# Two-layer cross-attention with residual adds and split-precision products

A Trainium2 kernel in raw Bass, and a series of changes to it. Each change is traced through the code, then its result is given.

Layer 0 runs as a twelve-step pipeline in which TensorE makes scores, VectorE and GpSimd build the softmax and ScalarE takes the exponentials, while the steps also carry the first projections of layer 1. Projected keys and queries of layer 1 are cut into three bf16 parts by ScalarE, VectorE and GpSimd, stored to DRAM scratch by the sync queue and reloaded as stacked operands in `KS` and `QS`. A tail of eighteen projections follows, and behind most of them TensorE issues some of the 44 score blocks whose row maxima VectorE reduces ahead of the main loop. The main loop and a last group behind it cover ten groups of four heads, with scores and value products in PSUM, exponentials in `probs` and the next group's maxima interleaved. Semaphores order all engines, and PSUM banks are reused according to tables computed in Python such as `AHEAD_BANK` and `BANK_BEFORE`.

## The inputs

The reference program's inputs, by name, type and shape:

~~~text
x: float32 [2, 512, 320]
ctx_768: float32 [2, 1024, 192]
L0_xattn_w_q: float32 [320, 320]
L0_xattn_w_k: float32 [192, 320]
L0_xattn_w_v: float32 [192, 320]
L0_xattn_w_k_dis: float32 [192, 320]
L0_xattn_w_v_dis: float32 [192, 320]
L0_xattn_w_out: float32 [320, 320]
L0_xattn_b_out: float32 [320]
L1_xattn_Wq: float32 [320, 320]
L1_xattn_Wk: float32 [192, 320]
L1_xattn_Wv: float32 [192, 320]
L1_xattn_Wo: float32 [320, 320]
L1_xattn_bo: float32 [320]
~~~

## The kernel

This version passes the check below. Parts that the changes do not touch are left out, as marked.

~~~python
import concourse.bass as bass
import numpy as np
from concourse import mybir
from contextlib import ExitStack
ALU = mybir.AluOpType
ACT = mybir.ActivationFunctionType
AX = mybir.AxisListType
F32 = mybir.dt.float32
BF16 = mybir.dt.bfloat16
F32R = mybir.dt.float32r
def two_layer_cross_attention(nc, x, ctx_768, w_q0, w_k0, w_v0, w_kd0, w_vd0, w_out0, b_out0,
                              w_q1, w_k1, w_v1, w_o1, b_o1, out):
    B, SQ, DM = x.shape
    SK, DC = ctx_768.shape[1:]
    P = 128
    NT = B * SQ // P
    TB = NT // B
    NKT = SK // P
    H0, D0, NS, TOK = 8, 40, 3, 16
    SETS = (0, SK - TOK, TOK)
    KEY0 = NS * TOK
    COL0 = H0 * KEY0
    H1, D1, GH = 20, 16, 4
    GW = GH * D1
    GB = H1 // GH
    NG = B * GB
    CH = [(0, 128), (128, 128), (256, 64)]
    CC = [(0, 128), (128, 64)]
    HC = [(0, 3), (3, 3), (6, 2)]
    NPAIR = [(0, 0), (0, 1), (0, 2), (1, 0), (1, 1), (2, 0)]
    STK = len(NPAIR) * D1
    PB = 3
    BUF = 3
    LEAD = 12
    UNITS = GH * TB * 2
    MAX_BANK = [[0, 1, 0], [1, 0, 7, 1], [0, 7, 1, 0, 7], [1, 0, 7, 1], [0, 7, 1, 0], [1, 0, 1], [0, 1, 7, 0, 1], [7, 0, 1, 7]]
    PLACE = [sum(len(m) for m in MAX_BANK[:kt]) for kt in range(NKT)]
    KT_LEAD = PLACE.index(UNITS - LEAD)
    BANK_AT = sum(MAX_BANK, [])
    assert len(BANK_AT) == UNITS
    FREED_BY = []
    for at in range(UNITS):
        FREED_BY.append(next(d for d in range(1, UNITS + 1) if BANK_AT[at - d] == BANK_AT[at]))
    TAIL_BANK = (0, 1, 3, 4)
    k_parts = nc.dram_tensor("k_parts", [3, B * DM, SK], BF16, kind="Internal").ap()
    q_parts = nc.dram_tensor("q_parts", [3, B * DM, SQ], BF16, kind="Internal").ap()
    with ExitStack() as ctx:
        def sb(name, shape, dt=F32):
            return ctx.enter_context(nc.sbuf_tensor(name, shape, dt))
        def passing(*tensors):
            with ExitStack() as place:
                return [place.enter_context(nc.sbuf_tensor(name, shape, F32)) for name, shape in tensors]
        def sem(name):
            return ctx.enter_context(nc.semaphore(name))
# ... lines 55 to 83 left out
        U = sb("U", [P, B, 3, DM])
# ... lines 85 to 93 left out
        KS = sb("KS", [P, BUF, GH, SK], BF16)
        QS = sb("QS", [P, BUF, GH, SQ], BF16)
        q0T = QS[:, :, :, :].rearrange("p a b c -> p (a b c)").bitcast(F32).rearrange(
            "p (c t) -> p c t", c=3)
        V = sb("V", [P, NG, NKT, GW])
        VS = sb("VS", [P, BUF, NKT, GH, 2 * D1])
# ... lines 100 to 115 left out
        ps = ctx.enter_context(nc.psum_tensor("ps", [P, 8, 512], F32))
# ... lines 117 to 126 left out
        kv0_mm, k0bd_made, v0bd_made = sem("kv0_mm"), sem("k0bd_made"), sem("v0bd_made")
        u_mm, u_copied = sem("u_mm"), sem("u_copied")
        s0_mm, max0_done, sub0_done = sem("s0_mm"), sem("max0_done"), sem("sub0_done")
        exp0_done, sum0_done, rec0_done, norm0_done = sem("exp0_done"), sem("sum0_done"), sem("rec0_done"), sem("norm0_done")
        pT_mm, pT_copied = sem("pT_mm"), sem("pT_copied")
        xb_done, x1_mm, x1_added = sem("xb_done"), sem("x1_mm"), sem("x1_added")
        x1T_mm, x1T_copied, x1b_done = sem("x1T_mm"), sem("x1T_copied"), sem("x1b_done")
        cT_low, x1T_low, w_high, w_low = sem("cT_low"), sem("x1T_low"), sem("w_high"), sem("w_low")
        proj_mm, v_copied = sem("proj_mm"), sem("v_copied")
        hi_done, rest_done, mid_done, lo_done = sem("hi_done"), sem("rest_done"), sem("mid_done"), sem("lo_done")
        stored = [sem(f"stored{k}") for k in range(B * 9)]
        stack_in = [sem(f"stack_in{j}") for j in range(BUF)]
        v_staged, max_mm, max_done = sem("v_staged"), sem("max_mm"), sem("max_done")
        neg_made, neg_step, neg_done, mT_mm, turned_read, m_in = sem("neg_made"), sem("neg_step"), sem("neg_done"), sem("mT_mm"), sem("turned_read"), sem("m_in")
        s_mm, exp_done, pv_mm = sem("s_mm"), sem("exp_done"), sem("pv_mm")
        o_copied, oT_mm, o_rec_done, o_norm = sem("o_copied"), sem("oT_mm"), sem("o_rec_done"), sem("o_norm")
        fT_mm, fT_copied, fT_low, fin_mm, fin_added, out_done = sem("fT_mm"), sem("fT_copied"), sem("fT_low"), sem("fin_mm"), sem("fin_added"), sem("out_done")
        k_units = [[("k", b, c, h) for c in range(3) for h in range(2)] for b in range(B)]
        v_units = [[("v", b, t) for t in range(NKT)] for b in range(B)]
        q_units = [[("q", b, c) for c in range(3)] for b in range(B)]
        STEPS = NT + 4
        k0, k1, v0 = k_units[0], k_units[1], v_units[0]
        plan = [k0[0:1] + v0[0:1], k0[1:2] + v0[1:2], k0[2:3] + v0[2:3], k0[3:4], k0[4:5], k0[5:6], [], [], q_units[0], v0[3:4] + k1[0:1], v0[4:5], v0[5:6]]
        assert len(plan) == STEPS
        late = v0[6:] + k1[1:] + q_units[1] + v_units[1]
        ahead_units = [(0, u) for u in range(UNITS)] + [(1, u) for u in range(LEAD)]
        in_step = {STEPS - 2: 0, STEPS - 1: 3}
        step_units, done = {}, 0
        for step, count in in_step.items():
            step_units[step] = ahead_units[done:done + count]
            done += count
        AHEAD_BANK = [n % 2 for n in range(done)] + [TAIL_BANK[n % len(TAIL_BANK)] for n in range(len(ahead_units) - done)]
        BANK_BEFORE = [max([m for m in range(n) if AHEAD_BANK[m] == AHEAD_BANK[n]], default=None) for n in range(len(ahead_units))]
        tail = []
        for n, u in enumerate(late):
            count = {"k": 2, "q": 4, "v": 3}[u[0]]
            tail.append((u, ahead_units[done:done + count]))
            done += count
        assert done >= len(ahead_units)
        TURN = 2 + next(n for n, (_, units) in enumerate(tail) if (0, UNITS - 1) in units)
        assert TURN < len(tail)
        f_tail = sum(len(step) for step in plan)
        order = [u for step in plan for u in step] + late
        split_no = {u: k for k, u in enumerate(u for u in order if u[0] != "v")}
        PROJ = (5, 6, 7)
        block = ctx.enter_context(nc.Block())
        def group_index(g):
            return g if isinstance(g, int) else g.with_bounds(min_val=0, max_val=NG - 1)
        def xT_bank(u):
            return u if u < 3 else u + 1
        def q0_bank(w):
            return (w + 3 if w < 3 else w + 6) % 4
        split_weights = [(wq0, wq0h, wq0l, 2, wq0_in), (wk1, wk1h, wk1l, 1, wk1_in), (wv1, wv1h, wv1l, 1, wv1_in), (wq1, wq1h, wq1l, 2, wq1_in),
                         (wo1, wo1h, wo1l, 2, wo1_in)]
        def products(w_cols, wh, wl, x_cols, xh, xl):
            whole = wh.shape[1] - 1
            rows = CH[2][1]
            pairs = []
            for k in range(whole):
                pairs += [(wh[:, k, w_cols], xh[:, k, x_cols]), (wh[:, k, w_cols], xl[:, k, x_cols]), (wl[:, k, w_cols], xh[:, k, x_cols])]
            pairs += [(wh[:, whole, w_cols], xh[:, whole, x_cols]), (wl[0:rows, whole, w_cols], xh[0:rows, whole, x_cols])]
            return [(a.bitcast(F32R), b.bitcast(F32R)) for a, b in pairs]
        def outputs_over_sums(g, o):
            dst = attn[:, :, bass.ds(group_index(g), 1), :].rearrange("p q o (h d) -> p q (o h) d", d=D1)
            o = o.rearrange("p (m c) -> p m c", c=2 * D1)[:, :, 0:D1].rearrange("p (q h) d -> p q h d", q=TB)
            return dst, o, o_rec[:, :].rearrange("p (q h) -> p q h", q=TB).unsqueeze(3).to_broadcast([P, TB, GH, D1])
        def load_weight(eng, dst, w, rows, s):
            whole, rest = w.shape[0] // rows, w.shape[0] % rows
            eng.dma_start(dst[0:rows, 0:whole, :], w[0:whole * rows, :].rearrange("(c p) n -> p c n", p=rows)).then_inc(s, 16)
            eng.dma_start(dst[0:rest, whole, :], w[whole * rows:, :]).then_inc(s, 16)
        @block.sync
        def _(sp):
# ... lines 199 to 207 left out
            load_weight(sp, wo1, w_o1, P, wo1_in)
            def store(u):
                k = split_no[u]
                sp.wait_ge(lo_done, k + 1)
                r = k % PB
                if u[0] == "q":
                    r0, n = CH[u[2]]
                    dst = q_parts[:, u[1] * DM + r0:u[1] * DM + r0 + n, :].rearrange("a r n -> r a n")
                    sp.dma_start(dst, parts[0:n, r, :, :]).then_inc(stored[k], 16)
                else:
                    r0, n = CH[u[2]]
                    dst = k_parts[:, u[1] * DM + r0:u[1] * DM + r0 + n, u[3] * 512:u[3] * 512 + 512].rearrange("a r n -> r a n")
                    sp.dma_start(dst, parts[0:n, r, :, :]).then_inc(stored[k], 16)
            def load(g, j, stack, scratch, parts_of):
                for n, a in enumerate(parts_of):
                    v = scratch[a, bass.ds(group_index(g) * GW, GW), :].rearrange("(h d) n -> d h n", d=D1)
                    sp.dma_start(stack[n * D1:n * D1 + D1, j, :, :], v).then_inc(stack_in[j], 16)
            def load_k(g, j):
                load(g, j, KS, k_parts, [pk for _, pk in NPAIR])
            def load_q(g, j):
                load(g, j, QS, q_parts, [pq for pq, _ in NPAIR])
            def scratch_written(units):
                for u in units:
                    sp.wait_ge(stored[split_no[u]], 16)
            for u in k_units[0]:
                store(u)
            scratch_written(k_units[0])
            load_k(0, 0)
            load_k(1, 1)
            store(q_units[0][0])
            store(q_units[0][1])
            scratch_written(q_units[0][0:1])
            sp.wait_ge(s0_mm, NT)
            load_q(0, 0)
            for u in q_units[0][2:]:
                store(u)
            for n, u in enumerate(k_units[1] + q_units[1]):
                if n == PB:
                    load_q(1, 1)
                store(u)
            scratch_written(q_units[0][1:] + k_units[1] + q_units[1])
            def max_rows(g, j):
                sp.wait_ge(turned_read, 2 * g if not isinstance(g, int) or g else 1)
                sp.dma_start(QS[STK:STK + 3, j, :, :], mT[:, :]).then_inc(m_in, 16)
            max_rows(0, 0)
            with sp.Fori(0, NG // BUF) as i:
                for j in range(BUF):
                    g = i * BUF + j
                    if j < BUF - 1:
                        sp.wait_ge(s_mm, g * 16 + 1)
# ... lines 258 to 265 left out
            for t in range(NT):
                sp.wait_ge(fin_added, t + 1)
                sp.dma_start(out.rearrange("b (t p) n -> (b t) p n", p=P)[t], xs[:, t, :]).then_inc(out_done, 16)
            sp.wait_ge(out_done, 16 * NT)
        @block.gpsimd
        def _(pool):
            def diagonal(m, done):
                pool.affine_select(out=m, in_=m, compare_op=ALU.not_equal, fill=1.0, base=0,
                                   pattern=[[-1, P]], channel_multiplier=1).then_inc(done, 1)
# ... lines 275 to 285 left out
            pool.wait_ge(mask_step, 2)
            pool.affine_select(out=mk, in_=mk, compare_op=ALU.is_ge, fill=0.0, base=D0 - 1,
                               pattern=[[D0, 3], [0, KEY0]], channel_multiplier=-1).then_inc(mask_step, 1)
            pool.wait_ge(mask_step, 3)
            pool.tensor_scalar(mask_v[:, :], mask_k[:, :], 0.5, None, ALU.mult).then_inc(mask_step, 1)
            pool.wait_ge(mask_step, 4)
            pool.tensor_scalar(mv[:, :, TOK:2 * TOK], mk[:, :, TOK:2 * TOK], 1.0, None, ALU.mult).then_inc(mask_ready, 1)
            pool.memset(v0bd, 0.0).then_inc(zero_ready, 1)
            pair_of_ones = float(np.array([0x3F803F80], np.uint32).view(np.float32)[0])
            pool.memset(one[:, :], 1.0).then_inc(ones_ready, 1)
            for b in range(B):
                pool.wait_ge(x_in[b], 16)
                pool.wait_ge(xT_mm, 3 * b + 3)
                pool.wait_ge(bias_in, 32)
                xb = xs[:, b * TB:(b + 1) * TB, :]
                pool.tensor_tensor(xb, xb, bias0[:, :].unsqueeze(1).to_broadcast([P, TB, DM]), ALU.add).then_inc(xb_done, 1)
            pool.wait_ge(w_low, 2 * len(split_weights))
            pool.memset(VS[:, :, :, :, :], 1.0).then_inc(ones_ready, 1)
            pool.wait_ge(q0_mm, 3 * B)
            pool.wait_ge(mask_ready, 1)
            pool.wait_ge(zero_ready, 1)
            pool.wait_ge(xb_done, B)
            pool.wait_ge(ones_ready, 2)
            pool.memset(KS[STK:STK + 3, 0:BUF - 1, :, :].rearrange("p a b c -> p (a b c)").bitcast(F32), pair_of_ones).then_inc(ones_ready, 1)
            pool.wait_ge(ones_ready, 3)
            def split(u):
                if u[0] == "v":
                    return
                k = split_no[u]
                n = CH[u[2]][1]
                pool.wait_ge(mid_done, k + 1)
                pool.tensor_tensor(parts[0:n, k % PB, 2, :], rest[0:n, k % 2, :], parts[0:n, k % PB, 1, :],
                                   ALU.subtract).then_inc(lo_done, 1)
            for s in range(STEPS):
                if 1 <= s <= NT:
                    t = s - 1
                    pool.wait_ge(rec0_done, t + 1)
                    e = d0[:, t % 3, :].rearrange("p (g k) -> p g k", k=TOK)
                    rb = rec0[:, t % 2, :].unsqueeze(2).to_broadcast([P, H0 * NS, TOK])
                    pool.tensor_tensor(e, e, rb, ALU.mult).then_inc(norm0_done, 1)
# ... lines 326 to 333 left out
            def stage_v(g, j):
                src = V[:, bass.ds(group_index(g), 1), :, :].rearrange("p o k (h d) -> p (o k) h d", h=GH)
                pool.tensor_copy(VS[:, j, :, :, 0:D1], src).then_inc(v_staged, 1)
            def neg_parts(g):
# ... lines 338 to 341 left out
                pool.wait_ge(neg_step, g * 3 + 1)
                pool.tensor_tensor(neg_r[:, :], neg[:, :], pv[0], ALU.subtract).then_inc(neg_step, 1)
                pool.wait_ge(neg_step, g * 3 + 2)
                pool.tensor_tensor(pv[1], neg_r[:, :], one[:, :], ALU.mult).then_inc(neg_step, 1)
                pool.wait_ge(neg_step, g * 3 + 3)
                pool.tensor_tensor(pv[2], neg_r[:, :], pv[1], ALU.subtract).then_inc(neg_done, 1)
            def divide(g):
                pool.wait_ge(o_rec_done, g + 1)
                pool.tensor_tensor(*outputs_over_sums(g, o_turned[:, :]), ALU.mult).then_inc(o_norm, 1)
            pool.wait_ge(ones_ready, 3)
            for u, _ in tail:
                split(u)
# ... lines 354 to 356 left out
            pool.wait_ge(v_staged, 1)
            pool.memset(KS[STK:STK + 3, BUF - 1, :, :].rearrange("p b c -> p (b c)").bitcast(F32), pair_of_ones).then_inc(ones_ready, 1)
            pool.wait_ge(ones_ready, 4)
            with pool.Fori(0, NG // BUF) as i:
                for j in range(BUF):
# ... lines 362 to 372 left out
        def _(act):
# ... lines 374 to 377 left out
            def copy_q0(b, c0, c1):
                for c in range(c0, c1):
                    w = 3 * b + c
                    n = HC[c][1] * D0
                    act.wait_ge(q0_mm, w + 1)
                    act.copy(q0T[0:n, c, b * SQ:(b + 1) * SQ], ps[0:n, q0_bank(w), :]).then_inc(q0_copied, 1)
            def copy_context(v):
                qd, c = v // 2, v % 2
                n = CC[c][1]
                act.wait_ge(cT_mm, v + 1)
                act.copy(cT[0:n, c, qd * 512:qd * 512 + 512].bitcast(F32R), ps[0:n, 4 + v % 4, :]).then_inc(cT_copied, 1)
            def weight_high(w, high, low, whole, w_in):
                n = CH[2][1]
                act.wait_ge(w_in, 32)
                act.copy(high[:, 0:whole, :].bitcast(F32R), w[:, 0:whole, :]).then_inc(w_high, 1)
                act.copy(high[0:n, whole, :].bitcast(F32R), w[0:n, whole, :]).then_inc(w_high, 1)
                act.copy(high[n:2 * n, whole, :].bitcast(F32R), w[0:n, whole, :]).then_inc(w_high, 1)
            def x_transposed(b):
                for c, (_, n) in enumerate(CH):
                    act.wait_ge(xT_mm, 3 * b + c + 1)
                    act.copy(x0T[0:n, c, b * SQ:(b + 1) * SQ].bitcast(F32R), ps[0:n, xT_bank(3 * b + c), :]).then_inc(x_high, 1)
            x_transposed(0)
            weight_high(*split_weights[0])
# ... lines 401 to 414 left out
            for y in range(3 * B):
                b, k = y // 3, y % 3
                act.wait_ge(u_mm, y + 1)
                act.copy(U[:, b, k, :], ps[:, 6 + y % 2, 0:DM]).then_inc(u_copied, 1)
            behind = []
            def second_part():
                while behind:
                    k, n = behind.pop(0)
                    act.wait_ge(rest_done, k + 1)
                    act.copy(parts[0:n, k % PB, 1, :], rest[0:n, k % 2, :]).then_inc(mid_done, 1)
            def take(u, f):
                if len(behind) == 2 or f >= f_tail:
                    second_part()
                act.wait_ge(proj_mm, f + 1)
                if u[0] == "v":
                    g0 = u[1] * GB
                    act.copy(V[:, g0:g0 + GB, u[2], :], ps[:, PROJ[f % 3], 0:DM].rearrange("p (g n) -> p g n", g=GB)).then_inc(v_copied, 1)
                    return
                k = split_no[u]
                n = CH[u[2]][1]
                if k >= PB:
                    act.wait_ge(stored[k - PB], 16)
                act.copy(parts[0:n, k % PB, 0, :], ps[0:n, PROJ[f % 3], :]).then_inc(hi_done, 1)
                behind.append((k, n))
            def mT_copy(g, bank=7):
                act.wait_ge(mT_mm, g + 1)
                if not isinstance(g, int):
                    act.wait_ge(m_in, g * 16)
                act.copy(mT[:, :], ps[:, bank, :].bitcast(BF16)[0:3 * GH, 0:SQ]).then_inc(turned_read, 1)
            f = 0
            for s in range(STEPS):
                if s < NT:
                    act.wait_ge(sub0_done, s + 1)
                    act.activation(d0[:, s % 3, :], d0[:, s % 3, :], ACT.Exp, scale=float(D0) ** -0.5).then_inc(exp0_done, 1)
                second_part()
                if 2 <= s < NT + 2:
                    t = s - 2
                    act.wait_ge(pT_mm, t + 1)
                    if t >= 2:
                        act.wait_ge(x1_mm, t - 1)
                    act.copy(pT[:, t % 2, :], ps[:, 2, 0:COL0]).then_inc(pT_copied, 1)
                if 4 <= s < NT + 4:
                    t = s - 4
                    act.wait_ge(x1T_mm, t + 1)
                    act.copy(xT[:, 0:2, t * P:(t + 1) * P].bitcast(F32R), ps[:, 4, 0:2 * P].rearrange("p (c n) -> p c n", c=2)).then_inc(x1T_copied, 1)
                    act.copy(xT[0:64, 2, t * P:(t + 1) * P].bitcast(F32R), ps[0:64, 4, 2 * P:3 * P]).then_inc(x1T_copied, 1)
                for u in plan[s]:
                    take(u, f)
# ... lines 463 to 468 left out
            def exp_pair(g, kt, p):
                n = g * 16 + (2 * kt + p)
                act.wait_ge(s_mm, n + 1)
                if kt >= 2:
                    act.wait_ge(pv_mm, g * NKT + (kt - 1))
                act.activation(probs[:, (2 * kt + p) % 4, :, :], ps[:, 2 + 2 * p:4 + 2 * p, :], ACT.Exp,
                               scale=float(D1) ** -0.5).then_inc(exp_done, 1)
            def copy_o(g):
                act.wait_ge(pv_mm, g * NKT + NKT)
                act.copy(o_raw[:, :], ps[:, 6, :]).then_inc(o_copied, 1)
            def copy_turned(g):
                act.wait_ge(oT_mm, g + 1)
                act.copy(o_turned[:, :], ps[:, 7, :]).then_inc(turned_read, 1)
            def copy_final(t):
                act.wait_ge(fT_mm, t + 1)
                if t >= 2:
                    act.wait_ge(fin_mm, t - 1)
                bk = 0 if t < TB else 2 + t % 2
                act.copy(oT[:, t % 2, 0:2, :].bitcast(F32R), ps[:, bk, 0:2 * P].rearrange("p (c n) -> p c n", c=2)).then_inc(fT_copied, 1)
                act.copy(oT[0:64, t % 2, 2, :].bitcast(F32R), ps[0:64, bk, 2 * P:3 * P]).then_inc(fT_copied, 1)
            def group(g, j, i, last):
                for kt in range(NKT):
                    if kt == 0:
                        if j > 0 or last:
                            copy_o(g - 1)
                        else:
                            with act.If(i > 0):
                                copy_o(g - 1)
                    if kt < NKT - 1:
                        exp_pair(g, kt + 1, 0)
                        exp_pair(g, kt + 1, 1)
                        if kt == 0:
                            if j > 0 or last:
                                copy_turned(g - 1)
                            else:
                                with act.If(i > 0):
                                    copy_turned(g - 1)
                    elif not last:
                        for p in range(2):
                            n = g * 16 + 16 + p
                            act.wait_ge(s_mm, n + 1)
                            act.wait_ge(pv_mm, g * NKT + (NKT - 1))
                            act.activation(probs[:, p, :, :], ps[:, 2 + 2 * p:4 + 2 * p, :], ACT.Exp,
                                           scale=float(D1) ** -0.5).then_inc(exp_done, 1)
                    if kt == KT_LEAD and not last:
                        mT_copy(g + 1)
                    if last and kt % 2 == 0:
                        copy_final(kt // 2)
# ... lines 517 to 526 left out
        def _(dve):
            def x_transposed(b):
                for c, (_, n) in enumerate(CH):
                    cols = slice(b * SQ, (b + 1) * SQ)
                    low = x0Tl[:, c, cols] if c < 2 else x0T[n:2 * n, 2, cols]
                    dve.wait_ge(x_high, 3 * b + c + 1)
                    dve.tensor_tensor(low.bitcast(F32R), ps[0:n, xT_bank(3 * b + c), :], x0T[0:n, c, cols], ALU.subtract).then_inc(x_low, 1)
            def weight_low(m):
                w, high, low, whole, _ = split_weights[m]
                n = CH[2][1]
                dve.wait_ge(w_high, 3 * m + 3)
                dve.tensor_tensor(low[:, 0:whole, :].bitcast(F32R), w[:, 0:whole, :], high[:, 0:whole, :], ALU.subtract).then_inc(w_low, 1)
                dve.tensor_tensor(low[0:n, whole, :].bitcast(F32R), w[0:n, whole, :], high[0:n, whole, :], ALU.subtract).then_inc(w_low, 1)
            x_transposed(0)
            weight_low(0)
            x_transposed(1)
            for v in range(8):
# ... lines 544 to 551 left out
                low = cTl[:, 0, qd * 512:qd * 512 + 512] if c == 0 else cT[n:2 * n, 1, qd * 512:qd * 512 + 512]
                dve.tensor_tensor(low.bitcast(F32R), bank, cT[0:n, c, qd * 512:qd * 512 + 512], ALU.subtract).then_inc(cT_low, 1)
            for m in range(1, len(split_weights)):
                weight_low(m)
            dve.wait_ge(mask_ready, 1)
            for kv, (bank, made, mask) in enumerate(((4, k0bd_made, mask_k), (5, v0bd_made, mask_v))):
                dve.wait_ge(kv0_mm, kv + 1)
                if kv:
                    dve.wait_ge(zero_ready, 1)
                for c, (h0, nh) in enumerate(HC):
                    n = nh * D0
                    src = ps[0:n, bank, c * B * KEY0:(c + 1) * B * KEY0].rearrange("p (b k) -> p b k", b=B)
                    dst = v0bd[0:n, c, :, h0 * KEY0:(h0 + nh) * KEY0] if kv else k0bd[0:n, c, :, 0:nh * KEY0]
                    dve.tensor_tensor(dst.rearrange("p b (h k) -> p b h k", h=nh),
                                      src.unsqueeze(2).to_broadcast([n, B, nh, KEY0]),
                                      mask[0:n, 0:nh * KEY0].rearrange("p (h k) -> p h k", h=nh).unsqueeze(1).to_broadcast([n, B, nh, KEY0]),
                                      ALU.mult).then_inc(made, 1)
            def leave_rest(u, f):
                if u[0] == "v":
                    return
                k = split_no[u]
                n = CH[u[2]][1]
                dve.wait_ge(hi_done, k + 1)
                if k >= 2:
                    dve.wait_ge(lo_done, k - 1)
                dve.tensor_tensor(rest[0:n, k % 2, :], ps[0:n, PROJ[f % 3], :], parts[0:n, k % PB, 0, :],
                                  ALU.subtract).then_inc(rest_done, 1)
            def maximum(g, j, u, bank):
                n = g * UNITS + u
                dve.wait_ge(max_mm, n + 1)
                dve.tensor_reduce(mx[:, j, u:u + 1], ps[:, bank, :], AX.X, ALU.max).then_inc(max_done, 1)
            def negate(g, j):
                dve.wait_ge(max_done, g * UNITS + UNITS)
                dve.wait_ge(neg_done, g)
                dve.tensor_reduce(neg[:, :], mx[:, j, :].rearrange("p (m h) -> p m h", h=2), AX.X, ALU.max,
                                  negate=True).then_inc(neg_made, 1)
            f = 0
            for s in range(STEPS):
                if s < NT:
# ... lines 591 to 596 left out
                    dve.tensor_tensor(d0[:, s % 3, :].rearrange("p (g k) -> p g k", k=TOK), sc,
                                      max0[:, s % 2, :].unsqueeze(2).to_broadcast([P, H0 * NS, TOK]),
                                      ALU.subtract).then_inc(sub0_done, 1)
                if 1 <= s <= NT:
                    t = s - 1
# ... lines 602 to 611 left out
                if 3 <= s < NT + 3:
                    t = s - 3
                    dve.wait_ge(x1_mm, t + 1)
                    dve.wait_ge(xb_done, t // TB + 1)
                    dve.tensor_tensor(xs[:, t, :], ps[:, 3, 0:DM], xs[:, t, :], ALU.add).then_inc(x1_added, 1)
                if 4 <= s < NT + 4:
                    t = s - 4
                    cols = slice(t * P, (t + 1) * P)
                    dve.wait_ge(x1T_copied, 2 * t + 2)
                    dve.tensor_tensor(xTl[:, :, cols].bitcast(F32R), ps[:, 4, 0:2 * P].rearrange("p (c n) -> p c n", c=2),
                                      xT[:, 0:2, cols], ALU.subtract).then_inc(x1T_low, 1)
                    dve.tensor_tensor(xT[64:P, 2, cols].bitcast(F32R), ps[0:64, 4, 2 * P:3 * P], xT[0:64, 2, cols],
                                      ALU.subtract).then_inc(x1T_low, 1)
# ... lines 625 to 629 left out
            def invert_sums(g, o, read):
                dve.wait_ge(*read)
                dve.reciprocal(o_rec[:, :], o.rearrange("p (m c) -> p m c", c=2 * D1)[:, :, D1]).then_inc(o_rec_done, 1)
            def group(g, j, i, last):
                for kt in range(NKT):
                    if kt == 1:
                        if j > 0 or last:
                            invert_sums(g - 1, o_turned[:, :], (turned_read, 2 * g + 1))
                        else:
                            with dve.If(i > 0):
                                invert_sums(g - 1, o_turned[:, :], (turned_read, 2 * g + 1))
                    if last:
                        continue
                    ahead = j + (2 if kt >= KT_LEAD else 1)
                    def maxima():
                        for n, bank in enumerate(MAX_BANK[kt]):
                            maximum(g + ahead - j, ahead % BUF, (PLACE[kt] + n + LEAD) % UNITS, bank)
                    if kt < KT_LEAD or j < BUF - 1:
                        maxima()
                    else:
                        with dve.If(i < NG // BUF - 1):
                            maxima()
                    if kt == KT_LEAD - 1:
                        negate(g + 1, (j + 1) % BUF)
# ... lines 654 to 663 left out
            def final_low(t):
                bank = ps[:, 0 if t < TB else 2 + t % 2, :]
                dve.wait_ge(fT_copied, 2 * t + 2)
                dve.tensor_tensor(oTl[:, t % 2, :, :].bitcast(F32R), bank[:, 0:2 * P].rearrange("p (c n) -> p c n", c=2),
                                  oT[:, t % 2, 0:2, :], ALU.subtract).then_inc(fT_low, 1)
                dve.tensor_tensor(oT[64:P, t % 2, 2, :].bitcast(F32R), bank[0:64, 2 * P:3 * P], oT[0:64, t % 2, 2, :],
                                  ALU.subtract).then_inc(fT_low, 1)
            def final(t):
                dve.wait_ge(fin_mm, t + 1)
                dve.wait_ge(x1b_done, t + 1)
                bk = 1 if t < TB else 4 + t % 2
                dve.tensor_tensor(xs[:, t, :], ps[:, bk, 0:DM], xs[:, t, :], ALU.add).then_inc(fin_added, 1)
# ... lines 676 to 690 left out
        def _(pe):
            def mm_chain(dst, pairs, s=None):
                for n, (l, r) in enumerate(pairs):
                    m = pe.matmul(dst, l, r, start=(n == 0), stop=(n == len(pairs) - 1))
                if s is not None:
                    m.then_inc(s, 1)
                return m
            pe.wait_ge(id_ready, 1)
            def turn_x(b):
                pe.wait_ge(x_in[b], 16)
                for c, (r0, n) in enumerate(CH):
                    u = 3 * b + c
                    for k in range(TB):
                        m = pe.transpose(ps[0:n, xT_bank(u), k * P:(k + 1) * P], xs[:, b * TB + k, r0:r0 + n], ident_f[:, :])
                    m.then_inc(xT_mm, 1)
# ... lines 706 to 718 left out
            def turn_context(v):
                qd, c = v // 2, v % 2
                r0, n = CC[c]
                pe.wait_ge(c_in[qd // 2], 16)
                if v >= 4:
                    pe.wait_ge(cT_low, v - 3)
                for k in range(4):
                    m = pe.transpose(ps[0:n, 4 + v % 4, k * P:(k + 1) * P], cs[:, qd * 4 + k, r0:r0 + n], ident_f[:, :])
                m.then_inc(cT_mm, 1)
# ... lines 728 to 748 left out
                cs_in = [c for c, (h0, nh) in enumerate(HC) if h0 * KEY0 < (k + 1) * P and (h0 + nh) * KEY0 > k * P]
                mm_chain(ps[:, 6 + y % 2, 0:DM],
                         [(v0bd[0:HC[c][1] * D0, c, b, k * P:(k + 1) * P], wout0[0:HC[c][1] * D0, c, :]) for c in cs_in], u_mm)
            pe.wait_ge(q0_copied, 3 * B)
            pe.wait_ge(k0bd_made, 3)
            def evacuated(u):
                if u[0] == "v":
                    pe.wait_ge(v_copied, u[1] * NKT + u[2] + 1)
                else:
                    pe.wait_ge(rest_done, split_no[u] + 1)
            def project(u, f):
                bank = PROJ[f % 3]
                pe.wait_ge(w_low, 2 * len(split_weights))
                pe.wait_ge(cT_low, 8)
                if f >= 3:
                    evacuated(order[f - 3])
                if u[0] == "k":
                    _, b, c, h = u
                    r0, n = CH[c]
                    keys = slice(b * SK + h * 512, b * SK + h * 512 + 512)
                    mm_chain(ps[0:n, bank, :], products(slice(r0, r0 + n), wk1h, wk1l, keys, cT, cTl), proj_mm)
                elif u[0] == "v":
                    _, b, t = u
                    pairs = products(slice(0, DM), wv1h, wv1l, slice(b * SK + t * P, b * SK + (t + 1) * P), cT, cTl)
                    mm_chain(ps[:, bank, 0:DM], [(x_part, w_part) for w_part, x_part in pairs], proj_mm)
                else:
                    _, b, c = u
                    r0, n = CH[c]
                    pe.wait_ge(x1T_low, 2 * TB * (b + 1))
                    mm_chain(ps[0:n, bank, :], products(slice(r0, r0 + n), wq1h, wq1l, slice(b * SQ, (b + 1) * SQ), xT, xTl), proj_mm)
            def max_scores(j, u, bank):
                h, qt, half = u // (2 * TB), u // 2 % TB, u % 2
                pe.matmul(ps[:, bank, :], QS[0:STK, j, h, qt * P:(qt + 1) * P], KS[0:STK, j, h, half * 512:half * 512 + 512],
                          start=True, stop=True).then_inc(max_mm, 1)
            per_load = 16 * 2 * len(NPAIR)
            def max_ahead(units):
                for g, m in units:
                    k = g * UNITS + m
                    if k == 0:
                        pe.wait_ge(sub0_done, NT)
                    if m == 0:
                        pe.wait_ge(stack_in[g], per_load)
                    if k == AHEAD_BANK.index(3):
                        pe.wait_ge(x1_added, NT)
                    if k == AHEAD_BANK.index(4):
                        pe.wait_ge(x1T_low, 2 * NT)
                    if BANK_BEFORE[k] is not None:
                        pe.wait_ge(max_done, BANK_BEFORE[k] + 1)
                    max_scores(g, m, AHEAD_BANK[k])
            f = 0
            for s in range(STEPS):
                if s < NT:
                    if s >= 2:
                        pe.wait_ge(sub0_done, s - 1)
                    for c, (h0, nh) in enumerate(HC):
                        n = nh * D0
# ... lines 805 to 835 left out
            def neg_rows(g, bank=7):
                pe.wait_ge(neg_done, g + 1)
                for qt in range(TB):
                    m = pe.transpose(ps[:, bank, :].bitcast(BF16)[0:3 * GH, qt * P:(qt + 1) * P], neg_p[:, :, :, qt], ident_b[:, :])
                m.then_inc(mT_mm, 1)
# ... lines 841 to 848 left out
            def values(g, j, kt):
                pe.wait_ge(exp_done, g * 16 + (2 * kt + 2))
                for h in range(GH):
                    m = pe.matmul(ps[2 * D1 * h:2 * D1 * (h + 1), 6, :], VS[:, j, kt, h, :],
                                  probs[:, (2 * kt + h // 2) % 4, h % 2, :], start=(kt == 0), stop=(kt == NKT - 1))
                m.then_inc(pv_mm, 1)
            def turn_o(g):
# ... lines 856 to 860 left out
                else:
                    pe.wait_ge(turned_read, 2 * g)
                    pe.wait_ge(max_done, g * UNITS + UNITS + LEAD)
                for qt in range(TB):
                    m = pe.transpose(ps[:, 7, qt * P:(qt + 1) * P], o_raw[:, qt * P:(qt + 1) * P], ident_f[:, :])
                m.then_inc(oT_mm, 1)
            def final_turn(t):
                b, qt = t // TB, t % TB
                if t < TB:
                    pe.wait_ge(o_norm, GB)
                    if t == 0:
                        pe.wait_ge(max_done, NG * UNITS)
                    else:
                        pe.wait_ge(fT_low, 2 * t)
                else:
                    pe.wait_ge(o_norm, NG)
                    pe.wait_ge(fT_low, 2 * (t - 1))
                bk = 0 if t < TB else 2 + t % 2
                for c in range(2):
                    pe.transpose(ps[:, bk, c * P:(c + 1) * P], attn[:, qt, b * GB + 2 * c:b * GB + 2 * c + 2, :].rearrange("p g n -> p (g n)"), ident_f[:, :])
                pe.transpose(ps[0:64, bk, 2 * P:3 * P], attn[:, qt, b * GB + 4, :], ident_f[:, :]).then_inc(fT_mm, 1)
            def final_mm(t):
                pe.wait_ge(fT_low, 2 * t + 2)
                if t < TB:
                    if t >= 1:
                        pe.wait_ge(fin_added, t)
                else:
                    pe.wait_ge(fin_added, t - 1)
                bk = 1 if t < TB else 4 + t % 2
                mm_chain(ps[:, bk, 0:DM], [(x_part, w_part) for w_part, x_part in
                                                products(slice(0, DM), wo1h, wo1l, slice(0, P), oT[:, t % 2, :, :], oTl[:, t % 2, :, :])], fin_mm)
            def group(g, j, i, last):
                for kt in range(NKT):
                    ahead = j + (2 if kt >= KT_LEAD else 1)
                    gg, jj = g + ahead - j, ahead % BUF
                    def maxima(n0, n1):
                        if last or n0 == n1:
                            return
                        if n0 == 0 and kt in (0, KT_LEAD):
                            pe.wait_ge(stack_in[jj], (i + ahead // BUF + 1) * per_load)
                        for at in range(PLACE[kt] + n0, PLACE[kt] + n1):
                            u = (at + LEAD) % UNITS
                            pe.wait_ge(max_done, gg * UNITS + u + 1 - FREED_BY[at])
                            if at == BANK_AT.index(7):
                                pe.wait_ge(turned_read, 2 * g + 1)
                            if BANK_AT[at] == 7 and kt == KT_LEAD + 1:
                                pe.wait_ge(turned_read, 2 * g + 2)
                            max_scores(jj, u, BANK_AT[at])
                    def maxima_if(n0, n1):
                        if last or n0 == n1 or kt < KT_LEAD or j < BUF - 1:
                            maxima(n0, n1)
                        else:
                            with pe.If(i < NG // BUF - 1):
                                maxima(n0, n1)
                    maxima_if(0, 2)
                    if kt < NKT - 1:
                        scores(g, j, kt + 1, 0)
                    elif not last:
                        pe.wait_ge(m_in, g * 16 + 32)
                        if j == 1:
                            pe.wait_ge(ones_ready, 4)
                        scores(g + 1, (j + 1) % BUF, 0, 0)
                    count = len(MAX_BANK[kt])
                    late_from = min(3, count - 1)
                    maxima_if(2, late_from)
                    if kt < NKT - 1:
                        scores(g, j, kt + 1, 1)
                    elif not last:
                        scores(g + 1, (j + 1) % BUF, 0, 1)
                    if kt == 0:
                        if j > 0 or last:
                            turn_o(g)
                        else:
                            with pe.If(i > 0):
                                turn_o(g)
                        pe.wait_ge(v_staged, g + 1)
                    maxima_if(late_from, count)
                    if kt == KT_LEAD and not last:
                        neg_rows(g + 1)
                    values(g, j, kt)
                    if last:
                        if kt % 2 == 0:
                            final_turn(kt // 2)
                        else:
                            final_mm(kt // 2)
            pe.wait_ge(id_ready, 2)
            for n, (u, units) in enumerate(tail):
                project(u, f)
                f += 1
                max_ahead(units)
                if n == TURN:
                    neg_rows(0, 2)
            for u in order[-3:]:
                evacuated(u)
            pe.wait_ge(ones_ready, 3)
            pe.wait_ge(max_done, len(ahead_units))
            pe.wait_ge(m_in, 16)
            scores(0, 0, 0, 0)
            scores(0, 0, 0, 1)
# ... lines 960 to 969 left out
_INS = ['x', 'ctx_768', 'L0_xattn_w_q', 'L0_xattn_w_k', 'L0_xattn_w_v', 'L0_xattn_w_k_dis', 'L0_xattn_w_v_dis',
        'L0_xattn_w_out', 'L0_xattn_b_out', 'L1_xattn_Wq', 'L1_xattn_Wk', 'L1_xattn_Wv', 'L1_xattn_Wo', 'L1_xattn_bo']
_OUTS = [((2, 512, 320), 'float32')]
def kernel(**inputs):
# ... lines 974 to 979 left out
    for name in _INS:
        a = _np.ascontiguousarray(inputs[name])
        arrays[f"in_{name}_dram"] = a
        args.append(nc.dram_tensor(f"in_{name}_dram", a.shape, _mybir.dt.from_np(a.dtype), kind="ExternalInput").ap())
    for i, (shape, dtype) in enumerate(_OUTS):
        dt = _mybir.dt.from_np(_np.dtype(dtype))
        args.append(nc.dram_tensor(f"out_{i}_dram", shape, dt, kind="ExternalOutput").ap())
# ... lines 987 to 991 left out
~~~

## The check

Each version is built for the chip and then run in the instruction-level simulator with its race detector on. The run must end, and the outputs must be finite and agree with the reference within bounds. A version can fail by a data race (a PSUM bank conflict among them), a semaphore race, a deadlock, NaN or inf, wrong values, a read of memory that it has not written, or a refusal by the build. The simulator fills memory that was never written with NaN and refuses most reads of bytes that still belong to an earlier tile.

## Change 1, to the kernel above

~~~diff
--- before.py
+++ after.py
@@ -150,7 +150,7 @@
         assert len(plan) == STEPS
         late = v0[6:] + k1[1:] + q_units[1] + v_units[1]
         ahead_units = [(0, u) for u in range(UNITS)] + [(1, u) for u in range(LEAD)]
-        in_step = {STEPS - 2: 0, STEPS - 1: 3}
+        in_step = {STEPS - 2: 2, STEPS - 1: 3}
         step_units, done = {}, 0
         for step, count in in_step.items():
             step_units[step] = ahead_units[done:done + count]
@@ -159,7 +159,7 @@
         BANK_BEFORE = [max([m for m in range(n) if AHEAD_BANK[m] == AHEAD_BANK[n]], default=None) for n in range(len(ahead_units))]
         tail = []
         for n, u in enumerate(late):
-            count = {"k": 2, "q": 4, "v": 3}[u[0]]
+            count = {"k": 2, "q": 3, "v": 3}[u[0]]
             tail.append((u, ahead_units[done:done + count]))
             done += count
         assert done >= len(ahead_units)
~~~

The change schedules two first-group maximum units in step `STEPS - 2`, which had none, and lowers the count behind each `q` projection in `late` from four to three. Two things are to be checked: whether `stack_in[0]` can reach `per_load` while TensorE waits for it in step `STEPS - 2`, and whether `BANK_BEFORE` still orders every `max_scores` write after the `maximum` that last read its bank.

`stack_in[0]` receives six transfers of 16 from `load_k(0, 0)` and six from `load_q(0, 0)`, 192 in all, which is `per_load`. Before `load_q(0, 0)` the sync queue waits for `lo_done` 8, `stored[6]` and `s0_mm` 8. `q_units[0]` is `plan[8]`, and step `STEPS - 2` is step 10. In step 8 the third `take` on ScalarE finds `len(behind) == 2`, so `second_part` raises `mid_done` to 8, which `split` needs for units 6 and 7. No wait in this chain names `max_mm` or `max_done`, so the load completes while TensorE stands in step 10.

With `done = 5`, `AHEAD_BANK` is 0, 1, 0, 1, 0 and then 0, 1, 3, 4 repeating. `BANK_BEFORE[5]` is 4, `BANK_BEFORE[6]` is 3, and from unit 9 it is `k - 4`. VectorE's queue is strict FIFO (the Trainium skill, "TensorE: Matmul & The Clock Gate"), so `max_done` at `BANK_BEFORE[k] + 1` covers that reduction and all before it. Units 7 and 8, first in banks 3 and 4, wait for `x1_added` 8 and `x1T_low` 16.

Verdict: it passes the check.

Result: the version passed the check.

## Change 2, to the kernel above

~~~diff
--- before.py
+++ after.py
@@ -150,7 +150,7 @@
         assert len(plan) == STEPS
         late = v0[6:] + k1[1:] + q_units[1] + v_units[1]
         ahead_units = [(0, u) for u in range(UNITS)] + [(1, u) for u in range(LEAD)]
-        in_step = {STEPS - 2: 0, STEPS - 1: 3}
+        in_step = {STEPS - 2: 0, STEPS - 1: 4}
         step_units, done = {}, 0
         for step, count in in_step.items():
             step_units[step] = ahead_units[done:done + count]
@@ -159,7 +159,7 @@
         BANK_BEFORE = [max([m for m in range(n) if AHEAD_BANK[m] == AHEAD_BANK[n]], default=None) for n in range(len(ahead_units))]
         tail = []
         for n, u in enumerate(late):
-            count = {"k": 2, "q": 4, "v": 3}[u[0]]
+            count = {"k": 2, "q": 3, "v": 4}[u[0]]
             tail.append((u, ahead_units[done:done + count]))
             done += count
         assert done >= len(ahead_units)
~~~

The change schedules four maximum units instead of three in the last step, and in the tail three instead of four per `q` projection and four instead of three per `v` projection. Two things are to be checked: whether `AHEAD_BANK` and `BANK_BEFORE` keep each bank unwritten until its `maximum` has finished, and whether `neg_done` can be reached when TensorE calls `neg_rows(0, 2)` at the recomputed `TURN`.

`done` is 4 before the tail, so `AHEAD_BANK` starts 0, 1, 0, 1 and continues 0, 1, 3, 4 from unit 4. `BANK_BEFORE` is 0, 1, 2, 3 for units 2 to 5, `None` for units 6 and 7, and `k - 4` from unit 8. `maximum` adds one to `max_done` per unit on a strict FIFO queue, so `max_done` at `BANK_BEFORE[k] + 1` means that the bank's last reduction has finished. Units 6 and 7 are `AHEAD_BANK.index(3)` and `AHEAD_BANK.index(4)`; their waits for `x1_added` 8 and `x1T_low` 16 clear banks 3 and 4.

The tail counts give 4 + 2·4 + 5·2 + 3·3 = 31 units before entry 10, so unit 31 is the first of that entry and `TURN` is 12. `negate` for group 0 asks for `max_done` 32 and `neg_done` 0. GpSimd's loop over `tail` splits eight units, the last at entry 9, and `second_part` at the head of entry 10's `take` raises `mid_done` to 18 for it. Everything behind `neg_done` is therefore available before entry 12.

Verdict: it passes the check.

Result: the version passed the check.

## Change 3, to the kernel above

~~~diff
--- before.py
+++ after.py
@@ -148,7 +148,7 @@
         k0, k1, v0 = k_units[0], k_units[1], v_units[0]
         plan = [k0[0:1] + v0[0:1], k0[1:2] + v0[1:2], k0[2:3] + v0[2:3], k0[3:4], k0[4:5], k0[5:6], [], [], q_units[0], v0[3:4] + k1[0:1], v0[4:5], v0[5:6]]
         assert len(plan) == STEPS
-        late = v0[6:] + k1[1:] + q_units[1] + v_units[1]
+        late = k1[1:3] + v0[6:7] + k1[3:5] + v0[7:8] + k1[5:] + q_units[1] + v_units[1]
         ahead_units = [(0, u) for u in range(UNITS)] + [(1, u) for u in range(LEAD)]
         in_step = {STEPS - 2: 0, STEPS - 1: 3}
         step_units, done = {}, 0
@@ -159,7 +159,7 @@
         BANK_BEFORE = [max([m for m in range(n) if AHEAD_BANK[m] == AHEAD_BANK[n]], default=None) for n in range(len(ahead_units))]
         tail = []
         for n, u in enumerate(late):
-            count = {"k": 2, "q": 4, "v": 3}[u[0]]
+            count = {"k": 2, "q": 4, "v": 4}[u[0]]
             tail.append((u, ahead_units[done:done + count]))
             done += count
         assert done >= len(ahead_units)
@@ -880,15 +880,15 @@
                     pe.transpose(ps[:, bk, c * P:(c + 1) * P], attn[:, qt, b * GB + 2 * c:b * GB + 2 * c + 2, :].rearrange("p g n -> p (g n)"), ident_f[:, :])
                 pe.transpose(ps[0:64, bk, 2 * P:3 * P], attn[:, qt, b * GB + 4, :], ident_f[:, :]).then_inc(fT_mm, 1)
             def final_mm(t):
-                pe.wait_ge(fT_low, 2 * t + 2)
+                pe.wait_ge(fT_copied, 2 * t + 2)
+                pe.wait_ge(wo1_in, 32)
                 if t < TB:
                     if t >= 1:
                         pe.wait_ge(fin_added, t)
                 else:
                     pe.wait_ge(fin_added, t - 1)
                 bk = 1 if t < TB else 4 + t % 2
-                mm_chain(ps[:, bk, 0:DM], [(x_part, w_part) for w_part, x_part in
-                                                products(slice(0, DM), wo1h, wo1l, slice(0, P), oT[:, t % 2, :, :], oTl[:, t % 2, :, :])], fin_mm)
+                mm_chain(ps[:, bk, 0:DM], [(oT[0:n, t % 2, c, :], wo1[0:n, c, :]) for c, (_, n) in enumerate(CH)], fin_mm)
             def group(g, j, i, last):
                 for kt in range(NKT):
                     ahead = j + (2 if kt >= KT_LEAD else 1)
@@ -944,10 +944,21 @@
                         else:
                             final_mm(kt // 2)
             pe.wait_ge(id_ready, 2)
+            pe.wait_ge(sub0_done, NT)
             for n, (u, units) in enumerate(tail):
                 project(u, f)
                 f += 1
-                max_ahead(units)
+                for g, m in units:
+                    if m == 0:
+                        pe.wait_ge(stack_in[g], per_load)
+                    k = g * UNITS + m
+                    if k == TAIL_BANK.index(3):
+                        pe.wait_ge(x1_added, NT)
+                    if k == TAIL_BANK.index(4):
+                        pe.wait_ge(x1T_low, 2 * NT)
+                    if k >= len(TAIL_BANK):
+                        pe.wait_ge(max_done, k + 1 - len(TAIL_BANK))
+                    max_scores(g, m, TAIL_BANK[k % len(TAIL_BANK)])
                 if n == TURN:
                     neg_rows(0, 2)
             for u in order[-3:]:
~~~

The change interleaves `v0` and `k1` projections in `late`, raises the `v` count to four, multiplies `oT` by unsplit `wo1` in `final_mm`, and inlines the tail's maximum units with `TAIL_BANK[k % len(TAIL_BANK)]`. Two things are to be checked: whether each unit's bank matches `AHEAD_BANK` and is free after the `max_done` wait, and whether `oT` and `wo1` hold valid, sufficiently precise values in `final_mm`.

Three units run in step `STEPS - 1`, so `max_ahead` writes units 0, 1 and 2 to banks 0, 1 and 0. The first tail entry is a `k` unit with a count of two and takes units 3 and 4. The inline code sends unit 3 to `TAIL_BANK[3]`, bank 4, where `AHEAD_BANK[3]` names bank 0; that disagreement is a second fault. Unit 4 goes to `TAIL_BANK[0]`, bank 0, after `pe.wait_ge(max_done, k + 1 - len(TAIL_BANK))`, which asks for 1.

`max_done` 1 says only that unit 0 was reduced. Unit 2 also lies in bank 0, and its `maximum` raises `max_done` to 3. TensorE can write unit 4 while VectorE reads unit 2. The Trainium skill, "PSUM — Partial Sum Buffer", calls any two of TensorE, ScalarE and VectorE in one bank and quadrant at once a collision, with corrupted reads.

In `final_mm`, `fT_copied` at `2 * t + 2` covers both copies into `oT`, and `wo1_in` 32 covers both loads. Leaving out `oTl` loses the low part. That code runs in the last group, long after the race in bank 0.

Verdict: it fails with a data race.

Result: the version failed with a data race.

~~~text
PsumBankConflict: PSUM bank conflict (core 0): DVE READ(ps) and the earlier PE WRITE(ps) both use PSUM bank 0, partitions 0-31, and nothing orders them: the earlier instruction is PE instruction #333 and engine DVE is only synchronized with PE instructions through #326. Two engines may not access one 2048-byte PSUM bank within the same 32-partition quadrant at the same time, reads included and whether or not their bytes overlap (here partitions 0-127 on PE and 0-127 on DVE): the bank is one single-ported RAM per partition and the hardware does not arbitrate. On trn2 the NEFF runs to completion and NRT reports TRAINIUM_NC_ERROR_TYPE_PSUM_COLLISION (NRT_EXEC_COMPLETED_WITH_ERR, code 1004), a colliding read can return corrupted data and a colliding Activation or DVE write is mostly dropped; measured for every pairing of a PE write, an Activation read or write and a DVE read or write in one block, clean across quadrants and across banks. Order the two with a semaphore wait, or put them on different banks. (neuron-cc's scheduler fences such pairs, in a pass concourse does not run; Tile serializes the accesses to each PSUM bank.)
[cut]
~~~

## Change 4, to the kernel above

~~~diff
--- before.py
+++ after.py
@@ -148,7 +148,7 @@
         k0, k1, v0 = k_units[0], k_units[1], v_units[0]
         plan = [k0[0:1] + v0[0:1], k0[1:2] + v0[1:2], k0[2:3] + v0[2:3], k0[3:4], k0[4:5], k0[5:6], [], [], q_units[0], v0[3:4] + k1[0:1], v0[4:5], v0[5:6]]
         assert len(plan) == STEPS
-        late = v0[6:] + k1[1:] + q_units[1] + v_units[1]
+        late = k1[1:3] + v0[6:7] + k1[3:5] + v0[7:8] + k1[5:] + q_units[1] + v_units[1]
         ahead_units = [(0, u) for u in range(UNITS)] + [(1, u) for u in range(LEAD)]
         in_step = {STEPS - 2: 0, STEPS - 1: 3}
         step_units, done = {}, 0
@@ -159,7 +159,7 @@
         BANK_BEFORE = [max([m for m in range(n) if AHEAD_BANK[m] == AHEAD_BANK[n]], default=None) for n in range(len(ahead_units))]
         tail = []
         for n, u in enumerate(late):
-            count = {"k": 2, "q": 4, "v": 3}[u[0]]
+            count = {"k": 2, "q": 4, "v": 4}[u[0]]
             tail.append((u, ahead_units[done:done + count]))
             done += count
         assert done >= len(ahead_units)
~~~

The change interleaves the remaining `v0` projections with those of `k1` in `late`, and raises the maximum units behind each `v` projection from three to four. Two things are to be checked: whether `v_copied`, `split_no` and the `stored` waits still count units in the order in which all engines handle them, and whether `neg_done` can be reached when TensorE calls `neg_rows(0, 2)` at the recomputed `TURN`.

`split_no` numbers the non-`v` units of `order`: `k0` is 0 to 5, `q_units[0]` 6 to 8, `k1` 9 to 14, `q_units[1]` 15 to 17, because `k1` keeps its own order around the two `v0` units. The sync queue stores in that sequence, so `stored[k - PB]` in `take` guards slot `k % PB`. The `v` units still come as `v0[6]`, `v0[7]`, then `v_units[1]`, so `u[1] * NKT + u[2] + 1` equals their position in `v_copied`. `project` looks up `order[f - 3]`, the unit that last held `PROJ[f % 3]`: entry 3 waits for `rest_done` 11 of `k1[1]`, entry 5 for `v_copied` 7 of `v0[6]`.

The tail takes 2, 2, 4, 2, 2, 4, 2, 4, 4, 4 units after the first three, so entry 9 holds units 29 to 32 and `TURN` is 11. `negate` needs `max_done` 32, whose matmuls are issued by entry 9. GpSimd's last tail split belongs to entry 9 too, and ScalarE raises `mid_done` to 18 at the head of entry 10's `take`. Nothing behind `neg_done` needs entry 11's transposes.

Verdict: it passes the check.

Result: the version passed the check.

## Change 5, on top of change 4

~~~diff
--- before.py
+++ after.py
@@ -148,7 +148,7 @@
         k0, k1, v0 = k_units[0], k_units[1], v_units[0]
         plan = [k0[0:1] + v0[0:1], k0[1:2] + v0[1:2], k0[2:3] + v0[2:3], k0[3:4], k0[4:5], k0[5:6], [], [], q_units[0], v0[3:4] + k1[0:1], v0[4:5], v0[5:6]]
         assert len(plan) == STEPS
-        late = k1[1:3] + v0[6:7] + k1[3:5] + v0[7:8] + k1[5:] + q_units[1] + v_units[1]
+        late = v0[6:] + k1[1:] + q_units[1] + v_units[1]
         ahead_units = [(0, u) for u in range(UNITS)] + [(1, u) for u in range(LEAD)]
         in_step = {STEPS - 2: 0, STEPS - 1: 3}
         step_units, done = {}, 0
~~~

The change puts the two remaining `v0` projections back at the front of `late`, ahead of the `k1` projections there, and keeps four maximum units behind each `v` projection. Two things are to be checked: whether `stack_in[1]` can reach `per_load` where the tail first takes a second-group unit, and whether `neg_done` can be reached when TensorE calls `neg_rows(0, 2)` at the recomputed `TURN`.

Three units precede the tail, and its entries take 4, 4, five times 2 and three times 4, so entry 9 holds units 29 to 32. Unit 32 is the first of group 1 and waits for `stack_in[1]` at 192. `load_k(1, 1)` gives 96. `load_q(1, 1)` gives the other 96 and is issued at `n == PB`, after the stores of `k1[0]` to `k1[2]`, the last of which waits for `lo_done` 12. `k1[2]` is entry 3, and ScalarE raises its `mid_done` in `second_part` at the head of entry 4's `take`. Entry 4 lies five entries before TensorE's wait, and the chain has no wait on group 1, so 192 is reached.

Unit 31 also sits in entry 9, so `TURN` is 11. `negate` for group 0 needs `max_done` 32 and `neg_done` 0, and TensorE has issued all 32 matmuls by entry 9. GpSimd's `for u, _ in tail:` loop waits for `mid_done` up to 18, for the `q` unit of entry 9. Entry 10's `take` begins with `second_part` and supplies it, ahead of `neg_rows(0, 2)` at entry 11.

Verdict: it passes the check.

Result: the version passed the check.

## Change 6, on top of change 5

~~~diff
--- before.py
+++ after.py
@@ -133,7 +133,7 @@
         x1T_mm, x1T_copied, x1b_done = sem("x1T_mm"), sem("x1T_copied"), sem("x1b_done")
         cT_low, x1T_low, w_high, w_low = sem("cT_low"), sem("x1T_low"), sem("w_high"), sem("w_low")
         proj_mm, v_copied = sem("proj_mm"), sem("v_copied")
-        hi_done, rest_done, mid_done, lo_done = sem("hi_done"), sem("rest_done"), sem("mid_done"), sem("lo_done")
+        whole_copied, hi_done, rest_done, mid_done, lo_done = sem("whole_copied"), sem("hi_done"), sem("rest_done"), sem("mid_done"), sem("lo_done")
         stored = [sem(f"stored{k}") for k in range(B * 9)]
         stack_in = [sem(f"stack_in{j}") for j in range(BUF)]
         v_staged, max_mm, max_done = sem("v_staged"), sem("max_mm"), sem("max_done")
@@ -159,7 +159,7 @@
         BANK_BEFORE = [max([m for m in range(n) if AHEAD_BANK[m] == AHEAD_BANK[n]], default=None) for n in range(len(ahead_units))]
         tail = []
         for n, u in enumerate(late):
-            count = {"k": 2, "q": 4, "v": 4}[u[0]]
+            count = {"k": 3, "q": 3, "v": 3}[u[0]]
             tail.append((u, ahead_units[done:done + count]))
             done += count
         assert done >= len(ahead_units)
@@ -168,6 +168,7 @@
         f_tail = sum(len(step) for step in plan)
         order = [u for step in plan for u in step] + late
         split_no = {u: k for k, u in enumerate(u for u in order if u[0] != "v")}
+        k_tail = sum(u[0] != "v" for step in plan for u in step)
         PROJ = (5, 6, 7)
         block = ctx.enter_context(nc.Block())
         def group_index(g):
@@ -313,6 +314,9 @@
                     return
                 k = split_no[u]
                 n = CH[u[2]][1]
+                if k >= k_tail:
+                    pool.wait_ge(whole_copied, k - k_tail + 1)
+                    pool.tensor_tensor(rest[0:n, k % 2, :], rest[0:n, k % 2, :], parts[0:n, k % PB, 0, :], ALU.subtract).then_inc(rest_done, 1)
                 pool.wait_ge(mid_done, k + 1)
                 pool.tensor_tensor(parts[0:n, k % PB, 2, :], rest[0:n, k % 2, :], parts[0:n, k % PB, 1, :],
                                    ALU.subtract).then_inc(lo_done, 1)
@@ -435,6 +439,9 @@
                 if k >= PB:
                     act.wait_ge(stored[k - PB], 16)
                 act.copy(parts[0:n, k % PB, 0, :], ps[0:n, PROJ[f % 3], :]).then_inc(hi_done, 1)
+                if k >= k_tail:
+                    act.wait_ge(lo_done, k - 1)
+                    act.copy(rest[0:n, k % 2, :], ps[0:n, PROJ[f % 3], :]).then_inc(whole_copied, 1)
                 behind.append((k, n))
             def mT_copy(g, bank=7):
                 act.wait_ge(mT_mm, g + 1)
@@ -571,6 +578,8 @@
                     return
                 k = split_no[u]
                 n = CH[u[2]][1]
+                if k >= k_tail:
+                    return
                 dve.wait_ge(hi_done, k + 1)
                 if k >= 2:
                     dve.wait_ge(lo_done, k - 1)
@@ -755,7 +764,11 @@
                 if u[0] == "v":
                     pe.wait_ge(v_copied, u[1] * NKT + u[2] + 1)
                 else:
-                    pe.wait_ge(rest_done, split_no[u] + 1)
+                    k = split_no[u]
+                    if k < k_tail:
+                        pe.wait_ge(rest_done, k + 1)
+                    else:
+                        pe.wait_ge(whole_copied, k - k_tail + 1)
             def project(u, f):
                 bank = PROJ[f % 3]
                 pe.wait_ge(w_low, 2 * len(split_weights))
~~~

The change has ScalarE copy tail `k` and `q` projections whole into `rest`, signalled by `whole_copied`, moves their first subtraction from VectorE to GpSimd, and makes every tail count three. Two things are to be checked: whether `rest_done` still counts units in order with two engines raising it, and whether the `lo_done` wait in `take` can be met and protects the `rest` slot being overwritten.

`k_tail` is 10, so VectorE raises `rest_done` for units 0 to 9 and GpSimd from unit 10. Unit 9 is `k1[0]`, taken in step 9, and `second_part` in step 10 makes ScalarE wait for `rest_done` 10. Only afterwards does ScalarE reach the tail and raise `whole_copied`, which GpSimd needs for its first increment. The two sources therefore never overlap, and within GpSimd the increments follow the units.

`take` waits for `lo_done` at `k - 1`, which says that `split` of unit `k - 2` has finished reading slot `k % 2`. That split needs `mid_done` `k - 1`, which `second_part` raised in an earlier call, since in the tail every `take` begins with it. From unit 11 on, `second_part` in turn waits for the subtraction of unit `k - 1`, fed by the preceding `whole_copied`; no link points forward. `whole_copied` also follows both ScalarE reads of the projection bank on a FIFO queue, so `evacuated` is right.

With counts of three, unit 31 falls in entry 9 and `TURN` is 11, after entry 10's `take` has raised the last `mid_done`.

Verdict: it passes the check.

Result: the version passed the check.

## Change 7, to the kernel above

~~~diff
--- before.py
+++ after.py
@@ -150,7 +150,7 @@
         assert len(plan) == STEPS
         late = v0[6:] + k1[1:] + q_units[1] + v_units[1]
         ahead_units = [(0, u) for u in range(UNITS)] + [(1, u) for u in range(LEAD)]
-        in_step = {STEPS - 2: 0, STEPS - 1: 3}
+        in_step = {STEPS - 2: 2, STEPS - 1: 3}
         step_units, done = {}, 0
         for step, count in in_step.items():
             step_units[step] = ahead_units[done:done + count]
~~~

The change schedules two maximum units of the first group in step `STEPS - 2`, which had none, so that five instead of three precede the tail. Two things are to be checked: whether `neg_done` can be reached when TensorE calls `neg_rows(0, 2)` at the recomputed `TURN`, and whether `stack_in[0]` can reach `per_load` while TensorE waits for it in step `STEPS - 2`.

Five units precede the tail, whose entries take 3, 3, five times 2 and three times 4: 5 + 6 + 10 + 12 = 33. Entry 9 holds units 29 to 32, so `TURN` is 11. `negate` for group 0 waits for `max_done` 32 and `neg_done` 0, and its last matmul belongs to entry 9. GpSimd's tail loop needs `mid_done` up to 18, for the `q` unit of entry 9, and ScalarE gives it in `second_part` at the head of entry 10's `take`. Nothing before `neg_done` depends on the transposes at entry 11.

`stack_in[0]` must reach 192, of which `load_k(0, 0)` and `load_q(0, 0)` supply 96 each. `load_q(0, 0)` follows `lo_done` 8, `stored[6]` and `s0_mm` 8. The eight score sets belong to steps with `s < NT`. `q_units[0]` is `plan[8]`, where the third `take` finds `len(behind) == 2` and raises `mid_done` to 8, letting `split` finish units 6 and 7. These are all step 9 or earlier and none waits for a maximum, so TensorE's wait in step 10 ends.

Verdict: it passes the check.

Result: the version passed the check.
